# A change to a kernel

A Trainium2 kernel in raw Bass. Each change is traced through the code before it is run; then its result is given, and at the end why.

## The inputs

From the reference program:

~~~python
kernel_name = 'mk_cond_resid_d4_seqx_r2_c4d35f'
~~~

The reference program's inputs, by name, type and shape:

~~~text
x: float32 [16, 512, 512]
cond_1024: float32 [16, 512]
L0_cond_W1: float32 [512, 512]
L0_cond_b1: float32 [512]
L0_cond_W2: float32 [512, 512]
L0_cond_b2: float32 [512]
L1_cond_Wx: float32 [512, 512]
L1_cond_Wh: float32 [512, 512]
L1_cond_b: float32 [512]
L2_cond_W_f: float32 [512, 512]
L2_cond_b_f: float32 [512]
L2_cond_W_i: float32 [512, 512]
L2_cond_b_i: float32 [512]
L2_cond_W_h: float32 [512, 512]
L2_cond_b_h: float32 [512]
L3_cond_base_layer: float32 [512, 512]
L3_cond_w1: float32 [512, 512]
L3_cond_b1: float32 [512]
L3_cond_w2: float32 [512, 8192]
L3_cond_b2: float32 [8192]
L3_cond_ln_g: float32 [512]
L3_cond_ln_b: float32 [512]
~~~

## The kernel

This version passes the check below. Parts that the changes do not touch are left out, as marked.

~~~python
import itertools
from contextlib import ExitStack
import concourse.bass as bass
from concourse import mybir
P = 128
B, T, D = 16, 512, 512
C = D // P
TS = 32
NBLK = T // TS
TOK = B * TS
RANK = 8
PADB = 32
PAIR = 2 * RANK
EPS2 = 1e-8
XT = 5
KINDS = "xfic"
# ... lines 17 to 23 left out
SEG = TS + 1
HALF = B // 2
# ... lines 26 to 29 left out
GM = 3 * C
CARRIED = 10
GROUPS = [("x", 0), ("x", 1), ("x", 2), ("x", 3), ("f", 0), ("i", 0), ("f", 1), ("i", 1), ("c", 0), ("f", 2), ("i", 2), ("c", 1),
# ... lines 33 to 46 left out
AHEAD = 4
JOINED = 3
def moved_up(table, kinds):
    out = {}
    for t, items in table.items():
        for item in items:
# ... lines 53 to 56 left out
            elif item[0] in kinds:
                at = (t if t >= CARRIED else t + TS) - AHEAD
                if at < TS:
                    out.setdefault(at, []).append((at + AHEAD, item))
# ... lines 61 to 68 left out
BY_DVE = 2 * TS
FIRST_REST = 8
def rest_at(first, gap=2):
    return {FIRST_REST + 16 * e + first + gap * m: (m, e + 1) for e in range(2) for m in range(C)}
REST_SHARES, REST_SCANS, REST_INFO = rest_at(0), rest_at(5), rest_at(8)
REST_FORGET, REST_TOTAL = rest_at(3), rest_at(6)
# ... lines 75 to 88 stand in the diff
BOUND_FIRST, BOUND_C, BOUND_STEP = 15, 30, 11
DVE_FIRST_EARLY = {BOUND_FIRST: [("zr", 0)], BOUND_C: [("zr", 1)]}
DVE_FIRST_LATE = {1: [("x11", 0), ("aw", 0, 0)], 2: [("hgT",), ("x11", 1), ("aw", 0, 1)], 3: [("x11", 2), ("aw", 0, 2)],
                  4: [("x11", 3), ("aw", 0, 3)], 5: [("aw", 1, 0), ("aw", 1, 1)], 6: [("aw", 1, 2), ("aw", 1, 3)], 7: [("aw", 2, 0), ("aw", 2, 1)],
# ... lines 93 to 99 left out
SUMS = C * 2 * B
def build(nc, a, out):
    with ExitStack() as ctx:
        def sb(name, shape, dt=F32):
            return ctx.enter_context(nc.sbuf_tensor(name, shape, dt))
        def ps(name, shape):
            return ctx.enter_context(nc.psum_tensor(name, shape, F32))
        def sem(name):
            return ctx.enter_context(nc.semaphore(name))
        x2_d, n_d = (nc.dram_tensor(s, [B, P, C, T], F32, kind="Internal").ap() for s in ("x2_d", "n_d"))
        xa_d = nc.dram_tensor("xa_d", [RANK, B, D], F32, kind="Internal").ap()
        xb_d = nc.dram_tensor("xb_d", [B, RANK, D], F32, kind="Internal").ap()
        xs_d = nc.dram_tensor("xs_d", [B, 2, RANK, D], F32, kind="Internal").ap()
        ident = sb("ident", [P, P])
        condT = sb("condT", [P, C, PADB])
        xt = [sb(f"xt{q}", [P, C, TOK]) for q in range(XT)]
        xw = [sb(f"xw{q}", [P, TS, C, B]) for q in range(2)]
        hbuf = sb("hbuf", [P, RING * OCT, C, B])
        whole = sb("wx_hi", [P, C, D], F32R), sb("wx_lo", [P, C, D], F32R)
# ... lines 119 to 122 left out
        wh_hi, wh_lo = (s[:].bitcast(F16).rearrange("p e (f d) -> p (e f) d", d=D) for s in scanS)
        with ExitStack() as early:
            late1, nst = (early.enter_context(nc.sbuf_tensor(name, [P, C, D], F32)) for name in ("late1", "nst"))
        x1hi, x1lo = sb("x1hi", [P, C, TOK], F32R), sb("x1lo", [P, C, TOK], F32R)
        x1h, x1l = sb("x1h", [P, C, TOK], F16), sb("x1l", [P, C, TOK], F16)
        with ExitStack() as early:
            stage1, stage2 = (early.enter_context(nc.sbuf_tensor(f"stage{e}", [P, C, D], F32)) for e in (1, 2))
        x2h, x2l = sb("x2h", [P, C, TOK], F16), sb("x2l", [P, C, TOK], F16)
        ys, xbt = sb("ys", [P, 2, D], F32R), sb("xbt", [P, 2, D], F32R)
        gates = sb("gates", [P, 6, TOK])
        fbuf, ibuf, rbuf = gates[:, 0:2], gates[:, 2:4], gates[:, 4:6]
# ... lines 134 to 141 left out
        pout = sb("pout", [P, C, B, SEG])
        hs = sb("hs", [P, C, 2, B], F16)
# ... lines 144 to 146 left out
        sbx, bias = bias6[:, 0, :], {k: bias6[:, n + 1, :] for n, k in enumerate("fic")}
        gain, offset = (bias6[:, n, :].unsqueeze(2).to_broadcast([P, C, B]) for n in (4, 5))
        whs, whr = sb("whs", [P, 4]), sb("whr", [1, 5])
        warm = sb("warm", [P, 1])
        three, amax = sb("three", [P, P], BF16), sb("amax", [P, 9, 5], BF16)
# ... lines 152 to 154 left out
        with ExitStack() as early:
            ae = early.enter_context(nc.sbuf_tensor("ae", [B, D], F32))
            sg, hg, aeT, hT = (early.enter_context(nc.sbuf_tensor(s, [P, P], F32)) for s in ("sg", "hg", "aeT", "hT"))
            aeT, hT = (s[:].rearrange("p (c b) -> p c b", c=C) for s in (aeT, hT))
        xa = sb("xa", [P, C, B, PAIR])
        xar = sb("xar", [P, D])
        hgT, zs = sb("hgT", [P, C, PADB]), sb("zs", [P, P])
        stat, ones = sb("stat", [B, 4]), sb("ones", [1, P])
        scale = sb("scale", [B, B])
# ... lines 164 to 183 stand in the diff
        lr = [rbuf[:, e, :].rearrange("p (r d) -> p r d", r=RANK) for e in range(2)]
        crow = xar[0:B, :]
        bhi, blo = whole
        braw = late1[:]
        xbraw, xbh, xbl = (xt[1][:, n, :] for n in range(3))
        nin = [chunked(xw[0]), late1[:]]
# ... lines 190 to 193 left out
        own = chunked(xw[1])
        spread_f, spread_i = (flat(s[:]).bitcast(F32).rearrange("p (e t) -> p e t", t=TOK) for s in (x1h, x1l))
        flast, ilast, rlast = ([s[:, m, :] if m < 2 else more[:, m - 2, :] for m in range(C)]
                               for s, more in ((fbuf, spread_f), (ibuf, spread_i), (rbuf, own[:, 0:2])))
        pz2, restart2 = own[:, 2, 0:B // 4 * SEG], own[:, 3, 0:B // 4 * SEG]
        cand = xt[(NBLK - 2) % XT]
        group = [slice(0, HALF), slice(HALF, HALF + B // 4), slice(HALF + B // 4, B)]
# ... lines 201 to 204 left out
        yp = [recb[:, 0:P], turned]
        obank = bank + [spare]
        def quarter(b, t):
            return obank[(NT * b + t) % len(obank)]
        (d_cond, d_w1, d_w2, d_wh, d_rows, d_crow, d_h1, d_bias, d_c2, d_f, d_i, d_c) = (
# ... lines 210 to 224 stand in the diff
        l_z = sem("l_z")
        d_xar, d_xb, d_xs, d_base, s_xat, s_xah, s_xal, s_xbh, s_xbl, s_b2, s_bh, s_bl = (
            sem("b_" + s) for s in "d_xar d_xb d_xs d_base s_xat s_xah s_xal s_xbh s_xbl s_b2 s_bh s_bl".split())
        d_e = {k: [sem(f"t_d_e{k}{q}") for q in range(2)] for k in "nx"}
        d_t = {k: [[sem(f"t_d_{k}{q}{h}") for h in range(2)] for q in range(2)] for k in "nx"}
        d_xbs, d_out = [sem(f"t_d_xbs{q}") for q in range(2)], [sem(f"t_d_out{t}") for t in range(NT)]
        (s_cb, s_nc, s_xc, s_one2, s_u, s_H, s_x3, s_x3h, s_x3l, s_pm, s_yp, s_yh, s_yf, s_yl, s_op, s_o, s_ol) = (
# ... lines 232 to 238 stand in the diff
            return h * C + m + 1
        def scanned(m, h):
            return 4 * C * (NBLK - 1) + rank(m, h) + (m + 1 if h == 0 else C)
        def final(m, h):
# ... lines 243 to 253 left out
        def _(sp):
# ... lines 255 to 268 left out
            def spill_half(kind, m, h):
                sp.wait_ge({"n": s_n, "x": s_X}[kind], final(m, h))
# ... lines 271 to 289 left out
            def factors_out(g):
                sp.wait_ge(s_lr, g + 1)
                for e in range(C):
                    src, d0 = lr[g % 2][e * PADB:e * PADB + B], (g % 2 * C + e) * (D // RANK)
                    dst = xa_d.rearrange("r b d -> b r d") if g < 2 else xb_d
                    sp.dma_start(dst[:, :, d0:d0 + D // RANK], src).then_inc(d_lr[g % 2], 16)
# ... lines 296 to 402 left out
            def load_factor(b):
# ... lines 404 to 406 left out
                else:
                    sp.wait_ge(s_c, C * NBLK)
# ... lines 409 to 419 left out
            for b in range(B):
# ... lines 421 to 427 left out
                if b + 2 in (HALF, HALF + B // 4):
                    for m in range(C):
                        sp.wait_ge(d_n[m], 16 * (NBLK + (1 if b + 2 == HALF else 2)))
                        sp.wait_ge(d_X[m], 16 * (NBLK + (1 if b + 2 == HALF else 2)))
# ... lines 432 to 436 left out
                if b + 3 in (HALF, HALF + B // 4):
                    for m in range(C):
                        spill_half("n", m, 1 if b + 3 == HALF else 2)
                        spill_half("x", m, 1 if b + 3 == HALF else 2)
# ... lines 441 to 443 left out
                sp.dma_start(out[B - 1, t * P:(t + 1) * P, :], oout[t]).then_inc(d_out[t], 16)
            for t in range(NT):
                sp.wait_ge(d_out[t], 16 * B)
        @block.tensor
# ... lines 448 to 458 stand in the diff
                    bound(35, 1, amax[:, 3:4, :], 7 * C)
                elif 0 < j and j + 2 < NBLK and t == BOUND_STEP:
# ... lines 461 to 484 stand in the diff
                    if b == (2 if kind == "x" else 0):
                        pe.wait_ge(s_w3l, C * (KINDS.index(kind) + 1))
                whi, wlo = whole if kind == "x" and b < 2 else half[kind]
                ahi, alo = ((x1hi, x1lo) if b < 2 else (x1h, x1l)) if kind == "x" else (x2h, x2l)
                for e in range(lo, hi):
                    k, term = e // 3, e % 3
                    if n == C and j == NBLK - 1:
                        k, term = (e // 2, e % 2) if e < 2 * C else (e - 2 * C, 2)
                    w, act = ((whi, ahi), (wlo, ahi), (whi, alo))[term]
                    if n == C and term == 0:
# ... lines 495 to 501 stand in the diff
                g, k = u // C, u % C
                pe.wait_ge(d_ring[u % 3], 16 * (u // 3 + 1))
                if u == 0:
                    pe.wait_ge(s_turned, 4)
                if k == 0 and g >= 2:
                    pe.wait_ge(s_lr, g - 1)
                for e in range(C):
                    last = nc.tensor.matmul(lrp[g % 2][e * PADB:(e + 1) * PADB, :], hgT[:, k, :], ring[u % 3][:, e * D:(e + 1) * D],
# ... lines 510 to 520 left out
            def turn(src, dst):
                nc.tensor.transpose(dst, src[:], ident[:]).then_inc(s_turn, 1)
            def keep_clock_small(n):
                for _ in range(n):
                    nc.tensor.matmul(spare[:, 0:P], ident[:], ident[:], start=True, stop=True)
            def keep_clock_first(n):
                for k in range(n):
                    nc.tensor.matmul(bank[0][:], whole[0][:, k, 0:P], whole[1][:, k, :], start=True, stop=True)
            def keep_clock_wide(n):
                for k in range(n):
                    nc.tensor.matmul(bank[0][:], half["f"][0][:, k % C, 0:P], half["i"][0][:, k % C, :], start=True, stop=True)
# ... lines 532 to 542 left out
            pe.wait_ge(s_turned, 1)
# ... lines 544 to 548 left out
            for e, k in ((0, 0), (0, 1), (1, 0), (1, 1), (0, 2), (0, 3), (1, 2), (1, 3)):
                pe.wait_ge(s_x1h, k + 1)
                pe.wait_ge((s_wxh, s_wxl)[e], k + 1)
                for m in range(C):
                    nc.tensor.matmul(bank[m][:], whole[e][:, k, m * P:(m + 1) * P], x1hi[:, k, :], start=(k == 0 and e == 0), stop=False)
                if (e, k) == (0, 3):
                    pe.wait_ge(s_ae, 1)
                    for c in range(C):
                        last = nc.tensor.matmul(cols[:, c, :], cent[:, c * P:(c + 1) * P], scale[:], start=True, stop=True)
                    last.then_inc(s_cols, 1)
                elif (e, k) == (1, 2):
                    pe.wait_ge(s_mx, 1)
                    pe.wait_ge(s_turned, 2)
# ... lines 562 to 569 left out
            pe.wait_ge(s_x1l, C)
            for m in range(C):
                for k in range(C):
                    last = nc.tensor.matmul(bank[m][:], whole[0][:, k, m * P:(m + 1) * P], x1lo[:, k, :], start=False, stop=(k == C - 1))
                last.then_inc(s_xp, 1)
                if m == 1:
# ... lines 576 to 594 stand in the diff
                for t in range(TS):
                    step(j, t)
                    if j + 1 < NBLK:
                        for e in range(t * QUOTA, (t + 1) * QUOTA):
                            group_part(e // GM, e % GM, e % GM + 1, j)
                    else:
# ... lines 601 to 623 stand in the diff
                    if n == 0:
                        pe.wait_ge(s_x2h, C * b + k + 1)
                    for e, w in enumerate(half[kind]):
                        nc.tensor.matmul(bank[n % C][:], w[:, k, m * P:(m + 1) * P], x2h[:, k, :], start=(k == 0 and e == 0), stop=False)
            def last_low(n):
                kind, m = LAST_GROUPS[n]
                for k in range(C):
                    if n == 0:
                        pe.wait_ge(s_lowd, k + 1)
                    last = nc.tensor.matmul(bank[n % C][:], half[kind][0][:, k, m * P:(m + 1) * P], x2l[:, k, :], start=False, stop=(k == C - 1))
                last.then_inc(made[kind], 1)
            keep_clock_wide(5)
# ... lines 636 to 644 left out
            def factor_products(b, m):
                q = b % 2
                pe.wait_ge(s_x3, C * b + m + 1)
                if m == 0:
                    if b:
                        pe.wait_ge(s_yf, b)
                    else:
                        pe.wait_ge(s_x3, C)
                        pe.wait_ge(s_xah, 1)
                        pe.wait_ge(s_xal, 1)
# ... lines 655 to 659 left out
            def chunk_products(b, m):
# ... lines 661 to 663 left out
                for t in range(NT):
# ... lines 665 to 668 left out
                    elif m == 0 and b:
                        pe.wait_ge(s_o, NT * b + t - len(bank))
# ... lines 671 to 676 left out
            for b in range(B):
# ... lines 678 to 685 left out
                for y, rows in ((ysh, PAIR), (ysl, RANK)):
# ... lines 687 to 692 left out
                    for m in range(C):
                        factor_products(b + 1, m)
        @block.scalar
        def _(act):
# ... lines 697 to 708 stand in the diff
                o = (TS * j + t) // OCT
# ... lines 710 to 716 stand in the diff
            def x1_high(q, m):
                act.wait_ge(s_x1, C * q + m + 1)
                if q and q != 2:
                    act.wait_ge(s_xp, C * q)
                nc.scalar.copy((x1hi if q < 2 else x1h)[:, m, :], xt[q % XT][:, m, :]).then_inc(s_x1h, 1)
            def input_products(q, m):
                act.wait_ge(s_xp, C * q + m + 1)
                if q >= 2 and m == 0:
# ... lines 725 to 731 stand in the diff
                if b:
                    act.wait_ge(s_c, C * b)
                else:
                    act.wait_ge(s_hyp, C * C)
                    act.wait_ge(s_up, C + m + 1)
                nc.scalar.copy(x2h[:, m, :], xt[b % XT][:, m, :]).then_inc(s_x2h, 1)
            def gate(b, kind, m, n):
                act.wait_ge(made[kind], C * b + m + 1)
                if kind == "f" and m == 0:
                    act.wait_ge(s_bd, known(b) if b > 2 else 8)
                scale = gscale[:, b, KINDS.index(kind):KINDS.index(kind) + 1]
                if C * b + m >= 2 and not (b == NBLK - 1 and m >= 2):
                    act.wait_ge(s_g if kind == "f" else s_n, C * b + m - 1)
                if kind == "i":
                    to = ibuf[:, m % 2, :] if b + 1 < NBLK else ilast[m]
                    nc.scalar.activation(to, bank[n % C][:], ACT.Sigmoid, bias=bias["i"][:, m:m + 1], scale=scale).then_inc(s_is, 1)
                elif b + 1 == NBLK:
# ... lines 749 to 758 stand in the diff
                    act.wait_ge(s_S, 4 * (C * (b - 1) + m + 1))
                    act.wait_ge(s_P, 2 * (C * (b - 1) + m + 1))
                else:
                    act.wait_ge(s_zero, 2)
                nc.scalar.activation(gst[:, m, :, 1:SEG], fbuf[:, m % 2, :].rearrange("p (b t) -> p b t", t=TS), ACT.Copy, bias=EPS2).then_inc(s_g, 1)
            def total_share(b, m):
# ... lines 765 to 767 left out
                nc.scalar.activation(left[:, m, :, b - 1], sfx[:, m % 2, :, 1], ACT.Copy, scale=sup[:, C - 1:C]).then_inc(s_t, 1)
            def forget_half(m, h):
                act.wait_ge(s_fr, final(m, h))
                act.wait_ge(s_S, 4 * (C * (last - 1) + m + 1))
                act.wait_ge(s_P, 2 * (C * (last - 1) + m + 1))
                nc.scalar.activation(gst[:, m, group[h], 1:SEG], flast[m][:, side[h]].rearrange("p (b t) -> p b t", t=TS),
                                     ACT.Copy, bias=EPS2).then_inc(s_g, 1)
            def total_half(m, h):
                act.wait_ge(s_S, scanned(m, h))
                nc.scalar.activation(left[:, m, group[h], last - 1], sfx[:, m % 2, group[h], 1], ACT.Copy, scale=sup[:, C - 1:C]).then_inc(s_t, 1)
            def weight_up(n):
# ... lines 779 to 781 left out
                act.wait_ge(s_bd, 4 if k + 1 < len(KINDS) else 12)
                piece = raw[KINDS[k]][:, m, :]
                nc.scalar.activation(piece, piece, ACT.Copy, scale=sup[:, k:k + 1]).then_inc(s_ws, 1)
            def block_up(q, m):
                if q:
                    act.wait_ge(s_x1l, 2 * C)
                else:
                    act.wait_ge(s_x2, C)
                nc.scalar.activation(xt[q][:, m, :], xt[q][:, m, :], ACT.Copy, scale=sup[:, C + q:C + q + 1]).then_inc(s_up, 1)
            def weight_high(n):
                act.wait_ge(s_ws, n + 1)
# ... lines 793 to 799 left out
            nc.scalar.dma_start(bias6[:], a["bias"]).then_inc(d_bias, 16)
            def wx_high(k):
                act.wait_ge(d_wx[k], 16)
                nc.scalar.copy(whole[0][:, k, :], wx[:, k, :]).then_inc(s_wxh, 1)
            act.wait_ge(s_z, 1)
            nc.scalar.activation(sg[:], z, ACT.Sigmoid).then_inc(s_sg, 1)
# ... lines 806 to 810 left out
            nc.scalar.activation(sg[:], z, ACT.Sigmoid).then_inc(s_sg, 1)
# ... lines 812 to 979 left out
        def _(pool):
# ... lines 981 to 1098 left out
            for m in range(C):
                at = slice(m * P, (m + 1) * P)
# ... lines 1101 to 1197 left out
        def _(dve):
            def x1_gated(q, m):
                dve.wait_ge(d_x[m], 16 * (q + 1))
                if q >= 2 and m == 0:
                    dve.wait_ge(s_bd, known(q) - 3 if q > 2 else 5)
                xs = xt[q % XT][:, m, :].rearrange("p (b t) -> p b t", t=TS)
                gate = gate2 if q < 2 else gate2s
                nc.vector.tensor_tensor(xs, xs, gate[:, m, :].unsqueeze(2).to_broadcast([P, B, TS]), ALU.mult).then_inc(s_x1, 1)
            def greatest(src, to):
                nc.vector.tensor_reduce(to, src, axis=AX.X, op=ALU.max, apply_absolute_value=True).then_inc(s_am, 1)
            def greatest_x(q, m):
                if q < 2:
                    dve.wait_ge(s_x1, C * q + m + 1)
# ... lines 1211 to 1218 left out
            def summed(g, at, n):
                nc.vector.tensor_reduce(total[:, 0:n], bounds[:, at:at + 5 * n].rearrange("p (n e) -> p n e", e=5), axis=AX.X, op=ALU.add).then_inc(s_bd, 1)
            def powers(g, lo, hi):
                part = total[:, 0:hi - lo]
                dve.wait_ge(s_bd, 8 * g + 1)
                nc.vector.tensor_scalar(part.bitcast(I32), part.bitcast(I32), 0x7F800000, None, ALU.bitwise_and).then_inc(s_bd, 1)
                dve.wait_ge(s_bd, 8 * g + 2)
                nc.vector.tensor_scalar(inv[:, lo:hi], part, LOW, TOP, ALU.mult, ALU.min).then_inc(s_bd, 1)
                dve.wait_ge(s_bd, 8 * g + 3)
                nc.vector.tensor_scalar(sup[:, lo:hi].bitcast(I32), inv[:, lo:hi].bitcast(I32), -1, 254 << 23, ALU.mult, ALU.add).then_inc(s_bd, 1)
                dve.wait_ge(s_bd, 8 * g + 4)
            def scaled_gate(q):
                nc.vector.tensor_scalar(gate2s, gate2, sup[:, C + q:C + q + 1], None, ALU.mult).then_inc(s_bd, 1)
            def outer(to, by_kind, by_block):
                shape = [P, 3, C]
                nc.vector.tensor_tensor(to, by_kind.unsqueeze(1).to_broadcast(shape), by_block.unsqueeze(2).to_broadcast(shape), ALU.mult).then_inc(s_bd, 1)
            def first_scales():
                nc.vector.tensor_scalar(inv[:, 0:1], inv[:, 0:1], whs[:, 2:3], None, ALU.mult).then_inc(s_bd, 1)
                dve.wait_ge(s_bd, 6)
                outer(gscale[:, 0:3, :], inv[:, 0:C], inv[:, C:C + 3])
                nc.vector.tensor_tensor(ratio[:, 1:3], inv[:, C:C + 2], sup[:, C + 1:C + 3], ALU.mult).then_inc(s_bd, 1)
            def info_scales():
                powers(1, C - 1, C)
                nc.vector.tensor_scalar(cwide[:], bias["c"], sup[:, C - 1:C], None, ALU.mult).then_inc(s_bd, 1)
                dve.wait_ge(s_bd, 13)
                outer(cbias[:, 0:3, :], cwide[:], sup[:, C:C + 3])
                nc.vector.tensor_copy(ratio[:, 0:1], sup[:, C:C + 1]).then_inc(s_bd, 2)
            def block_scales(q):
                nc.vector.tensor_scalar(gscale[:, q, :], inv[:, 0:C], inv[:, C + q:C + q + 1], None, ALU.mult).then_inc(s_bd, 1)
                nc.vector.tensor_scalar(cbias[:, q, :], cwide[:], sup[:, C + q:C + q + 1], None, ALU.mult).then_inc(s_bd, 1)
                nc.vector.tensor_tensor(ratio[:, q:q + 1], inv[:, C + q - 1:C + q], sup[:, C + q:C + q + 1], ALU.mult).then_inc(s_bd, 1)
            def gate_sum(b, m):
                dve.wait_ge(s_fs, C * b + m + 1)
                dve.wait_ge(s_is, C * b + m + 1)
# ... lines 1253 to 1259 stand in the diff
                piece = rbuf[:, m % 2, e * PW:(e + n) * PW]
                nc.vector.reciprocal(piece, piece).then_inc(s_r, n)
            def new_info(b, m, n):
                dve.wait_ge(s_c, C * b + m + 1)
# ... lines 1264 to 1266 left out
                else:
                    dve.wait_ge(s_xp, 2 * C)
                if m == 0:
                    dve.wait_ge(s_bd, known(b))
                nc.vector.scalar_tensor_tensor(nst[:, m, :], bank[n % C][:], cbias[:, b, m:m + 1], ibuf[:, m % 2, :],
                                               ALU.add, ALU.mult).then_inc(s_n, 1)
            def carry(b, m, h):
                part = slice(h * HALF, (h + 1) * HALF)
# ... lines 1275 to 1277 left out
                if m == 0 and h == 0:
                    dve.wait_ge(s_bd, known(b))
                nc.vector.tensor_scalar(pz.rearrange("p (b t) -> p b t", t=SEG)[:, :, 0], src, ratio[:, b:b + 1], None, ALU.mult).then_inc(s_car, 1)
            def decay(b, m, h):
                part = slice(h * HALF, (h + 1) * HALF)
# ... lines 1283 to 1287 left out
                nc.vector.tensor_tensor_scan(dst, src, pz, 0.0, ALU.mult, ALU.add).then_inc(s_P, 1)
            def suffix(b, m, e):
                part = slice(e * B // 4, (e + 1) * B // 4)
                if e == 0:
                    dve.wait_ge(s_g, C * b + m + 1)
                    before, chunk = (b, m - 2) if m >= 2 else (b - 1, m + 2)
                    if before >= 0:
                        dve.wait_ge(s_vs, C * before + chunk + 1)
                    else:
                        dve.wait_ge(s_xp, 2 * C)
                        dve.wait_ge(s_zero, 7)
                    if before >= 1:
                        dve.wait_ge(s_t, C * (before - 1) + chunk + 1)
                dst, src = (s[:, part, :].rearrange("p b t -> p (b t)")[:, ::-1] for s in (sfx[:, m % 2], gst[:, m]))
                nc.vector.tensor_tensor_scan(dst, src, restart[:, ::-1], inv[:, C - 1:C], ALU.mult, ALU.add).then_inc(s_S, 1)
            def first_seed(n):
                if n > BY_DVE:
                    return
# ... lines 1306 to 1313 stand in the diff
                if kind == "x1":
                    if j + 2 < NBLK:
                        x1_gated(j + 2, m)
                elif kind in ("a", "b"):
# ... lines 1318 to 1330 left out
                elif b >= 0:
# ... lines 1332 to 1335 left out
                    elif kind == "n":
                        new_info(b, m, GROUPS.index(("c", m)))
# ... lines 1338 to 1341 left out
            def factors(g):
# ... lines 1343 to 1346 left out
                nc.vector.tensor_tensor(lr[g % 2], lrp[g % 2][:].rearrange("p (d r) -> p r d", r=RANK),
                                        c2s[:, g, :].rearrange("p (d r) -> p r d", r=RANK), ALU.add).then_inc(s_lr, 1)
            def first_work(item):
# ... lines 1350 to 1363 left out
                    scaled_gate(2)
                elif item[0] == "z2":
                    first_scales()
                elif item[0] == "z3":
                    info_scales()
                else:
                    dve.wait_ge(s_turn, 4)
                    nc.vector.tensor_copy(hgT[:].rearrange("p c b -> p (c b)"), z).then_inc(s_turned, 1)
            nc.vector.memset(hs[:], 0.0).then_inc(s_hs, 1)
            nc.vector.memset(aeT, 0.0)
            nc.vector.memset(three[:], 3.0)
            nc.vector.memset(amax[:, C - 1, 0:C], 0.0)
            nc.vector.memset(amax[:, 0:C, 4], WMIN)
            nc.vector.memset(amax[:, C:, 4], XMIN)
            dve.wait_ge(d_crow, 16)
            nc.vector.tensor_reduce(stat[:, 0:1], crow, axis=AX.X, op=ALU.add).then_inc(s_ln, 1)
            dve.wait_ge(s_sg, 1)
            nc.vector.tensor_tensor(hg[:], z, sg[:], ALU.mult).then_inc(s_v, 1)
            dve.wait_ge(s_ln, 1)
            nc.vector.scalar_tensor_tensor(cent[:], stat[:, 0:1].to_broadcast([B, D]), -1.0 / D, crow, ALU.mult, ALU.add).then_inc(s_ln, 1)
            dve.wait_ge(s_turn, 1)
            nc.vector.tensor_copy(hT.rearrange("p c b -> p (c b)"), turned).then_inc(s_turned, 1)
            dve.wait_ge(s_ln, 3)
            nc.vector.tensor_scalar(stat[:, 2:3], stat[:, 1:2], 1.0 / D, LN_EPS, ALU.mult, ALU.add).then_inc(s_ln, 1)
            dve.wait_ge(s_turn, 2)
            nc.vector.tensor_scalar(gate2, by_batch, 2.0, None, ALU.add).then_inc(s_turned, 1)
            dve.wait_ge(s_turned, 2)
# ... lines 1391 to 1397 left out
            nc.vector.tensor_scalar(scale[:], ident[0:B, 0:B], stat[:, 0:1], None, ALU.mult).then_inc(s_ae, 1)
# ... lines 1399 to 1404 left out
            nc.vector.tensor_tensor(aeT[:, :, 0:B], aeT[:, :, 0:B], offset, ALU.add).then_inc(s_colsT, 1)
# ... lines 1406 to 1413 left out
            nc.vector.tensor_scalar(whr[:, 1:2].bitcast(I32), whr[:, 0:1].bitcast(I32), -1, 254 << 23, ALU.mult, ALU.add).then_inc(s_wh, 1)
# ... lines 1415 to 1422 left out
            nc.vector.tensor_scalar(wh_hi, wh, whs[:, 2:3], None, ALU.mult).then_inc(s_wh, 1)
# ... lines 1424 to 1426 left out
            nc.vector.scalar_tensor_tensor(wh_lo, wh, whs[:, 2:3], wh_hi, ALU.mult, ALU.subtract).then_inc(s_wh, 1)
            dve.wait_ge(s_turn, 3)
            nc.vector.tensor_scalar(h0wh[:], by_batch, whs[:, 2:3], None, ALU.mult).then_inc(s_turned, 1)
            for m in range(C // 2, C):
                dve.wait_ge(s_xp, m + 1)
                nc.vector.tensor_scalar(xw[0][:, :, m, :].rearrange("p t b -> p b t"), bank[m][:].rearrange("p (b t) -> p b t", t=TS),
                                        whs[:, 2:3], sbx[:, m:m + 1], ALU.mult, ALU.add).then_inc(s_xw, 1)
            dve.wait_ge(s_xw, C)
            dve.wait_ge(s_turned, 3)
            for j in range(NBLK):
                for t in range(TS):
# ... lines 1438 to 1450 stand in the diff
                        for item in DVE_FIRST_EARLY.get(t, []):
                            first_work(item)
                    elif j + 1 == NBLK:
                        for at, item in DVE_EARLY_LAST.get(t, []):
                            work(j, at, item)
                    else:
                        for item in DVE_EARLY.get(t, []):
                            if j > 1 or item[0] != "a":
# ... lines 1459 to 1464 stand in the diff
                    elif j + 1 == NBLK:
                        for at, item in DVE_LATE_LAST.get(t, []):
                            work(j, at, item)
                    else:
# ... lines 1469 to 1481 left out
                    if j == 1 and t == 8:
                        for m in range(2):
                            greatest_x(3, m)
                    if j == NBLK - 2 and 9 <= t < 9 + C:
# ... lines 1486 to 1492 stand in the diff
                        nc.vector.memset(gst[:, :, :, 0], 0.0).then_inc(s_zero, 1)
                        nc.vector.memset(restart, 0.0).then_inc(s_zero, 1)
                        dve.wait_ge(s_zero, 3)
                        nc.vector.tensor_copy(restart.rearrange("p (b t) -> p b t", t=SEG)[:, :, 0],
                                              inv[:, C - 1:C].to_broadcast([P, B // 4])).then_inc(s_zero, 1)
# ... lines 1498 to 1500 left out
            def hidden(k):
                b, m = k // C, k % C
                dve.wait_ge(s_u, k + 1)
                total = aux[:] if b else recb[:]
                if k:
                    dve.wait_ge(s_x3, k)
                else:
                    dve.wait_ge(s_one2, 2)
                    dve.wait_ge(s_rec, T)
                if b < 2:
                    loaded(dve, "n", k)
                nc.vector.tensor_tensor_scan(total, konst[:], nin[b % 2][:, m, :], 0.0, ALU.mult, ALU.add).then_inc(s_H, 1)
                loaded(dve, "x", k)
                dve.wait_ge(s_H, k + 1)
                nc.vector.tensor_tensor(xin[b % 2][:, m, :], xin[b % 2][:, m, :], total, ALU.add).then_inc(s_x3, 1)
# ... lines 1516 to 1520 left out
            def last_sum(m, h):
                dve.wait_ge(s_fs, C * last + m + 1)
                dve.wait_ge(s_is, C * last + m + 1)
                if h == 0 and m == 0:
                    dve.wait_ge(s_in, C * last)
                    dve.wait_ge(s_fr, C * last)
                nc.vector.scalar_tensor_tensor(rlast[m][:, side[h]], flast[m][:, side[h]], EPS2, ilast[m][:, side[h]],
                                               ALU.add, ALU.add).then_inc(s_gs, 1)
            def last_recip(m, h):
                dve.wait_ge(s_gs, final(m, h))
                nc.vector.reciprocal(rlast[m][:, side[h]], rlast[m][:, side[h]]).then_inc(s_r, 1)
            def last_share(m, h):
                dve.wait_ge(s_r, PIECES * C * (NBLK - 1) + rank(m, h))
# ... lines 1534 to 1538 left out
            def later(m, h):
# ... lines 1540 to 1546 left out
                for e in range(0, group[h].stop - group[h].start, B // 4):
                    part = slice(group[h].start + e, group[h].start + e + B // 4)
                    dst, src = (s[:, part, :].rearrange("p b t -> p (b t)")[:, ::-1] for s in (sfx[:, m % 2], gst[:, m]))
                    nc.vector.tensor_tensor_scan(dst, src, (restart2 if h else restart)[:, ::-1], inv[:, C - 1:C], ALU.mult, ALU.add).then_inc(s_S, 1)
# ... lines 1551 to 1568 left out
            def last_info(m, h):
                dve.wait_ge(s_vs, final(m, h))
                dve.wait_ge(d_n[m], 16 * last)
                to, share = nst[:, m, side[h]], ilast[m][:, side[h]]
# ... lines 1573 to 1667 left out
~~~

## The check

Each version is built for the chip and then run in the instruction-level simulator with its race detector on. The run must end, and the outputs must be finite and agree with the reference within bounds. A version can fail by a data race, a semaphore race, a deadlock, NaN or inf, wrong values, a read of memory that it has not written, or a refusal by the build. The simulator fills memory that was never written with NaN and refuses most reads of bytes that still belong to an earlier tile.

## Change 1, to the kernel above

~~~diff
--- before.py
+++ after.py
@@ -75,14 +75,14 @@
 REST_PRODUCT, REST_LATER = rest_at(4), rest_at(9)
 UNITS = {3 + (9 * u + 4) // 5: u for u in range(4 * C)}
 X_FIRST = 6
-X_COUNT = [0 if t < X_FIRST or t in UNITS else 5 if t in (6, 10, 15, 19) else 4 for t in range(30)]
-X_CUTS = list(itertools.accumulate(X_COUNT, initial=0))
+X_COUNT = [0 if t < X_FIRST else 1 if t in UNITS else 4 for t in range(27)]
+X_CUTS = [min(n, C * GM) for n in itertools.accumulate(X_COUNT, initial=0)]
 X_DONE = [next(t for t in range(len(X_COUNT)) if X_CUTS[t + 1] >= GM * (m + 1)) for m in range(C)]
 ACT_FIRST = {2: [("x1h1", 0)], 3: [("x1h1", 1)], 4: [("x1h1", 2)], 5: [("x1h1", 3)], 12: [("x", 0)],
-             17: [("u", 0), ("w", 0)], 18: [("u", 1), ("w", 1)], 19: [("x", 1), ("u", 2)], 20: [("w", 2), ("x1h", 0)], 21: [("u", 3), ("w", 3)],
-             22: [("x1h", 1), ("x1h", 2)], 23: [("x1h", 3), ("u", 4)], 24: [("x", 2), ("w", 4)], 25: [("u", 5), ("w", 5)], 26: [("u", 6), ("w", 6)],
-             27: [("u", 7), ("w", 7)], 28: [("up1", 0), ("up1", 1)], 29: [("up1", 2), ("up1", 3)], 30: [("x", 3), ("u", 8)], 31: [("w", 8), ("u", 9)]}
-ACT_SECOND = {0: [("w", 9), ("u", 10)], 1: [("w", 10), ("u", 11)], 2: [("up0", 0), ("x2h", 0)], 3: [("x", 0), ("up0", 1)], 4: [("x", 1), ("x2h", 1)],
+             16: [("x", 1)], 17: [("u", 0), ("w", 0)], 18: [("u", 1), ("w", 1)], 19: [("u", 2), ("w", 2)], 20: [("x1h", 0), ("u", 3)], 21: [("w", 3)],
+             22: [("x", 2)], 23: [("x1h", 1), ("x1h", 2)], 24: [("x1h", 3), ("u", 4)], 25: [("w", 4), ("u", 5)], 26: [("w", 5), ("u", 6)],
+             27: [("w", 6), ("u", 7)], 28: [("x", 3)], 29: [("w", 7), ("up1", 0)], 30: [("up1", 1), ("up1", 2)], 31: [("up1", 3), ("u", 8), ("w", 8)]}
+ACT_SECOND = {0: [("u", 9), ("w", 9), ("u", 10)], 1: [("w", 10), ("u", 11)], 2: [("up0", 0), ("x2h", 0)], 3: [("x", 0), ("up0", 1)], 4: [("x", 1), ("x2h", 1)],
               5: [("up0", 2), ("x2h", 2)], 6: [("x", 2), ("up0", 3)], 7: [("x2h", 3), ("w", 11)], 8: [("x", 3), ("u", 12)], 9: [("w", 12), ("u", 13)],
               10: [("f", 0)], 11: [("w", 13), ("u", 14)], 12: [("i", 0), ("w", 14)], 13: [("u", 15), ("w", 15)], 14: [("f", 1)], 15: [("x1h", 0)]}
 ACT_SECOND.update({t: items for t, items in ACT_WORK.items() if t > 15})
@@ -164,20 +164,19 @@
         sfx, left, fresh = sb("sfx", [P, 2, B, SEG]), sb("left", [P, C, B, NBLK]), sb("fresh", [P, B, NBLK])
         recb, aux, spare, konst = ps("recb", [P, TOK]), ps("aux", [P, TOK]), ps("spare", [P, TOK]), ps("konst", [P, TOK])
         bank = [ps(f"bank{i}", [P, TOK]) for i in range(4)]
-        sums = [recb[:, e * SUMS:(e + 1) * SUMS].rearrange("p (c a b) -> p c a b", c=C, a=2) for e in range(2)]
+        sums = [s[:, 0:SUMS].rearrange("p (c a b) -> p c a b", c=C, a=2) for s in (recb, aux)]
         turned = recb[:, 2 * P:3 * P]
         by_batch = turned.rearrange("p (c b) -> p c b", c=C)[:, :, 0:B]
         peak, spread = recb[0:1, 3 * P:4 * P], recb[:, C * 2 * B:C * 2 * B + 4]
         z, z3 = aux[:, 0:P], spare[:, 0:P]
         cols = spare[:, P:P + C * B].rearrange("p (c b) -> p c b", c=C)
-        xat = aux[:].rearrange("p (c r b) -> p c r b", c=C, r=RANK)
-        lrp = [aux, spare]
+        xat = bank[1][:].rearrange("p (c r b) -> p c r b", c=C, r=RANK)
+        lrp = [bank[2], bank[3]]
         hps, gate2, gate2s = (konst[:, e * C * B:(e + 1) * C * B].rearrange("p (c b) -> p c b", c=C) for e in range(3))
-        bounds = recb[:, 3 * P:4 * P]
-        halves = recb[:, 2 * P:2 * P + 2]
+        zt = spare[:, 0:P]
         restart = spare[:, HALF * SEG:(HALF + B // 4) * SEG]
-        fps = aux[:]
         pz = spare[:, 0:HALF * SEG]
+        bounds = spare[:, (HALF + B // 4) * SEG:TOK]
         w1T, w2T, w1h, wx, wh = stage1[:], chunked(xw[1]), xt[2][:], xt[4][:], gates[:, 0:C]
         raw = {"x": wx, "f": xt[3][:], "i": rawi[:], "c": xt[4][:]}
         ring = [flat(stage2[:]), flat(stage1[:]), flat(gates[:, 0:C])]
@@ -210,15 +209,15 @@
             sem("p_" + s) for s in "d_cond d_w1 d_w2 d_wh d_rows d_crow d_h1 d_bias d_c2 d_f d_i d_c".split())
         d_wx = [sem(f"p_d_wx{k}") for k in range(C)]
         d_raw = {"f": d_f, "i": d_i, "c": d_c}
-        s_am, s_bd, s_ws, s_up, s_hx, s_tok = (sem("v_" + s) for s in "s_am s_bd s_ws s_up s_hx s_tok".split())
+        s_am, s_bd, s_ws, s_up, s_hx, s_tok, s_seedv = (sem("v_" + s) for s in "s_am s_bd s_ws s_up s_hx s_tok s_seedv".split())
         d_ring, d_lr = [sem(f"p_d_ring{e}") for e in range(3)], [sem(f"p_d_lr{e}") for e in range(2)]
         (s_id, s_one, s_cols, s_colsT, s_z, s_zc, s_v, s_sg, s_turn, s_turned, s_ln, s_ae, s_mx, s_amx, s_wh, s_bc, s_wxh, s_wxl, s_w3h, s_w3l,
          s_hyp, s_lr) = (
             sem("p_" + s) for s in ("s_id s_one s_cols s_colsT s_z s_zc s_v s_sg s_turn s_turned s_ln s_ae s_mx s_amx s_wh s_bc s_wxh s_wxl s_w3h s_w3l "
                                     "s_hyp s_lr").split())
-        (s_x1, s_x1h, s_x1l, s_xp, s_xw, s_rec, s_halves, s_seed, s_pre, s_h, s_hb, s_hs, s_x2, s_x2h, s_x2l, s_lowd, s_f, s_i, s_c, s_fs, s_is, s_gs, s_r, s_fr,
+        (s_x1, s_x1h, s_x1l, s_xp, s_xw, s_rec, s_seed, s_pre, s_h, s_hb, s_hs, s_x2, s_x2h, s_x2l, s_lowd, s_f, s_i, s_c, s_fs, s_is, s_gs, s_r, s_fr,
          s_in, s_g, s_n, s_zero, s_car, s_P, s_X) = (
-            sem("r_" + s) for s in ("s_x1 s_x1h s_x1l s_xp s_xw s_rec s_halves s_seed s_pre s_h s_hb s_hs s_x2 s_x2h s_x2l s_lowd s_f s_i s_c s_fs s_is s_gs s_r s_fr "
+            sem("r_" + s) for s in ("s_x1 s_x1h s_x1l s_xp s_xw s_rec s_seed s_pre s_h s_hb s_hs s_x2 s_x2h s_x2l s_lowd s_f s_i s_c s_fs s_is s_gs s_r s_fr "
                                     "s_in s_g s_n s_zero s_car s_P s_X").split())
         d_x, d_n, d_X = ([sem(f"r_d_{s}{m}") for m in range(C)] for s in ("x", "n", "X"))
         s_S, s_t, s_vs, s_F = (sem("u_" + s) for s in "s_S s_t s_vs s_F".split())
@@ -232,7 +231,7 @@
             sem("t_" + s) for s in "s_cb s_nc s_xc s_one2 s_u s_H s_x3 s_x3h s_x3l s_pm s_yp s_yh s_yf s_yl s_op s_o s_ol".split())
         made = {"x": s_xp, "f": s_f, "i": s_i, "c": s_c}
         def emptied(kind):
-            return {"x": s_xw, "f": s_fs, "i": s_is, "c": s_n}[kind]
+            return {"x": s_xw, "f": s_gs, "i": s_is, "c": s_n}[kind]
         def known(q):
             return 8 * max(2, q)
         def rank(m, h):
@@ -448,11 +447,19 @@
         def _(pe):
             def bound(at, n, entries, seen):
                 pe.wait_ge(s_am, seen)
-                nc.tensor.matmul(bounds[:, at:at + 5 * n], three[:], entries.rearrange("p n e -> p (n e)"), start=False, stop=True, skip_group_check=True)
+                nc.tensor.matmul(bounds[:, at:at + 5 * n], three[:], entries.rearrange("p n e -> p (n e)"), start=True, stop=True)
             def step(j, t):
-                pe.wait_ge(s_hs, TS * j + t + 1)
-                if TS * j + t > BY_DVE:
-                    pe.wait_ge(s_seed, TS * j + t - BY_DVE)
+                n = TS * j + t
+                pe.wait_ge(s_h, 2 * n - 1)
+                if n > BY_DVE:
+                    pe.wait_ge(s_seed, n - BY_DVE)
+                else:
+                    pe.wait_ge(s_seedv, n)
+                for k in range(C):
+                    for m in range(C):
+                        nc.tensor.matmul(sums[t % 2][:, m, 0, :], wh_lo[:, k, m * P:(m + 1) * P], hs[:, k, 0, :],
+                                         start=False, stop=False, skip_group_check=True)
+                pe.wait_ge(s_hs, n + 1)
                 if j == 0 and t == BOUND_FIRST:
                     bound(0, 7, amax[:, 0:7, :], 6 * C)
                 elif j == 0 and t == BOUND_C:
@@ -461,24 +468,31 @@
                     bound(30 + 5 * j + 5, 1, amax[:, 7 + j % 2:8 + j % 2, :], C * (j + 7))
                 for k in range(C):
                     for m in range(C):
-                        for w in (wh_hi, wh_lo):
-                            last = nc.tensor.matmul(sums[t % 2][:, m].rearrange("p a b -> p (a b)"), w[:, k, m * P:(m + 1) * P],
-                                                    hs[:, k].rearrange("p a b -> p (a b)"), start=False, stop=(k == C - 1), skip_group_check=True)
+                        last = nc.tensor.matmul(sums[t % 2][:, m].rearrange("p a b -> p (a b)"), wh_hi[:, k, m * P:(m + 1) * P],
+                                                hs[:, k].rearrange("p a b -> p (a b)"), start=False, stop=(k == C - 1), skip_group_check=True)
                 last.then_inc(s_rec, 1)
             def bank_free(j, n):
                 if n >= C and (GROUPS[n - C][0] != "x" or j + 1 < NBLK):
                     kind, m = GROUPS[n - C]
                     pe.wait_ge(emptied(kind), C * (j + 1 if kind == "x" else j - 1) + m + 1)
-                elif j <= 1:
-                    pe.wait_ge(s_xw, C * j + n + 1 if j else C)
+                elif j == 0:
+                    pe.wait_ge(s_xw, C + n - 1 if n >= 2 else C)
+                elif j == 1:
+                    if n < 2:
+                        pe.wait_ge(s_xw, C + n + 3)
+                    else:
+                        pe.wait_ge(s_lr, n + 1)
                 else:
                     kind, m = GROUPS[3 * C + n % C]
                     pe.wait_ge(emptied(kind), C * (j - 2) + m + 1)
             def group_part(n, lo, hi, j):
                 kind, m = GROUPS[n]
                 b = j + 1 if kind == "x" else j - 1
+                to = bank[n % (C if j else 2)]
                 if lo == 0:
                     bank_free(j, n)
+                    if j == NBLK - 1 and n == C + 1:
+                        pe.wait_ge(s_xal, 1)
                     if kind == "x":
                         pe.wait_ge(s_x1h, C * (b + 1))
                         pe.wait_ge(s_x1l, C * (b + 1))
@@ -495,7 +509,7 @@
                         pe.wait_ge(s_x2h, C * b + k + 1)
                     elif n == C and term == 2:
                         pe.wait_ge(s_x2l, C * b + k + 1)
-                    last = nc.tensor.matmul(bank[n % C][:], w[:, k, m * P:(m + 1) * P], act[:, k, :], start=(e == 0), stop=(e == GM - 1))
+                    last = nc.tensor.matmul(to[:], w[:, k, m * P:(m + 1) * P], act[:, k, :], start=(e == 0), stop=(e == GM - 1))
                 if hi == GM:
                     last.then_inc(made[kind], 1)
             def factor_piece(u):
@@ -576,19 +590,20 @@
                     pe.wait_ge(s_zc, 1)
                     turn(zs, turned)
             pe.wait_ge(s_turned, 3)
-            nc.tensor.matmul(recb[:, 0:2 * SUMS], whole[0][:, 0, 0:P], x1hi[:, 0, 0:2 * SUMS], start=True, stop=True).then_inc(s_rec, 1)
+            nc.tensor.matmul(recb[:, 0:SUMS], whole[0][:, 0, 0:P], x1hi[:, 0, 0:SUMS], start=True, stop=True)
+            nc.tensor.matmul(aux[:, 0:SUMS], whole[0][:, 0, 0:P], x1hi[:, 0, 0:SUMS], start=True, stop=True).then_inc(s_rec, 1)
             pe.wait_ge(s_sg, 3)
             pe.wait_ge(s_wh, 9)
             for t in range(TS):
                 if t:
                     step(0, t)
                 if t == 1:
-                    turn(hg, z)
+                    turn(hg, zt)
                 if t < len(X_COUNT):
                     for e in range(X_CUTS[t], X_CUTS[t + 1]):
                         group_part(e // GM, e % GM, e % GM + 1, 0)
                 if t and t < X_FIRST:
-                    keep_clock_first(1 if t in UNITS else 4)
+                    keep_clock_first(1 if t in UNITS else 3)
                 if t in UNITS:
                     factor_piece(UNITS[t])
             for j in range(1, NBLK):
@@ -601,23 +616,24 @@
                         if t < C * GM // QUOTA - AHEAD:
                             if t == 0:
                                 pe.wait_ge(emptied("f"), C * (j - 1))
-                            keep_clock_wide(5)
+                            keep_clock_wide(3)
                         for e in range(max(C * GM, (t + AHEAD) * QUOTA), min(len(GROUPS) * GM, (t + AHEAD + 1) * QUOTA)):
                             group_part(e // GM, e % GM, e % GM + 1, j)
                         if t >= TS - AHEAD:
                             if t == TS - AHEAD:
                                 pe.wait_ge(emptied("f"), C * j)
-                            keep_clock_wide(5)
+                            keep_clock_wide(3)
                     if j == NBLK - 1 and t == 2:
                         pe.wait_ge(d_xar, 16)
-                        pe.wait_ge(s_gs, C * (j - 1))
+                        pe.wait_ge(emptied("i"), C * (j - 1))
                         for c in range(C):
                             last = nc.tensor.transpose(xat[:, c].rearrange("p r b -> p (r b)"), xar[:, c * P:(c + 1) * P], ident[:])
                         last.then_inc(s_xat, 1)
             b = NBLK - 1
             def last_free(n):
                 before, chunk = GROUPS[3 * C + n] if n < C else LAST_GROUPS[n - C]
-                pe.wait_ge(emptied(before), C * (b - 1 if n < C else b) + chunk + 1)
+                read = s_fs if n >= C and before == "f" else emptied(before)
+                pe.wait_ge(read, C * (b - 1 if n < C else b) + chunk + 1)
             def last_high(n):
                 kind, m = LAST_GROUPS[n]
                 for k in range(C):
@@ -697,12 +713,10 @@
             unscale = act.alloc_register("unscale")
             last = NBLK - 1
             def seed(n):
-                if n <= BY_DVE or n == T:
+                if n <= BY_DVE or n >= T:
                     return
                 if n % TS == 0:
                     act.wait_ge(s_xw, C * (n // TS + 1))
-                if n < T - 2 * TS and (n - 1) % TS == BOUND_STEP:
-                    act.wait_ge(s_bd, 8 * (n // TS + 1) + 1)
                 gate = xw[n // TS % 2][:, n % TS].unsqueeze(2).to_broadcast([P, C, 2, B])
                 nc.scalar.activation(sums[n % 2], gate, ACT.Copy, scale=0.5).then_inc(s_seed, 1)
             def tanh(j, t):
@@ -710,7 +724,7 @@
                 act.wait_ge(s_pre, TS * j + t + 1)
                 nc.scalar.activation(hs[:, :, 0, :], pre[t % 2][:], ACT.Tanh, scale=unscale).then_inc(s_h, 1)
                 nc.scalar.activation(hps, pre[t % 2][:], ACT.Tanh, scale=unscale).then_inc(s_h, 1)
-                seed(TS * j + t + 1)
+                seed(TS * j + t + 2)
                 if t % OCT == 0 and o >= RING:
                     act.wait_ge(s_x2, o - RING + 1)
                 nc.scalar.activation(hbuf[:, t % (RING * OCT)], pre[t % 2][:], ACT.Tanh, scale=unscale).then_inc(s_hb, 1)
@@ -725,7 +739,7 @@
                     if q >= 4:
                         act.wait_ge(s_seed, TS * (q - 1) - 1 - BY_DVE)
                     act.wait_ge(s_bd, known(q) if q > 2 else 8)
-                nc.scalar.activation(xw[q % 2][:, :, m, :].rearrange("p t b -> p b t"), bank[m][:].rearrange("p (b t) -> p b t", t=TS),
+                nc.scalar.activation(xw[q % 2][:, :, m, :].rearrange("p t b -> p b t"), bank[m % 2 if q == 1 else m][:].rearrange("p (b t) -> p b t", t=TS),
                                      ACT.Identity, bias=sbx[:, m:m + 1], scale=whs[:, 2:3] if q < 2 else gscale[:, q, 0:1]).then_inc(s_xw, 1)
             def x2_high(b, m):
                 act.wait_ge(s_x2, C * (b + 1))
@@ -749,10 +763,7 @@
                     nc.scalar.activation(flast[m], bank[n % C][:], ACT.Sigmoid, bias=bias["f"][:, m:m + 1], scale=scale).then_inc(s_fs, 1)
                 else:
                     nc.scalar.activation(fbuf[:, m % 2, :], bank[n % C][:], ACT.Sigmoid, bias=bias["f"][:, m:m + 1], scale=scale)
-                    act.wait_ge(s_gs, C * b + m) if C * b + m else act.wait_ge(s_lr, C)
-                    if b == NBLK - 2 and m == 0:
-                        act.wait_ge(s_xal, 1)
-                    nc.scalar.activation(fps, bank[n % C][:], ACT.Sigmoid, bias=bias["f"][:, m:m + 1], scale=scale).then_inc(s_fs, 1)
+                    nc.scalar.activation(bank[n % C][:], bank[n % C][:], ACT.Sigmoid, bias=bias["f"][:, m:m + 1], scale=scale).then_inc(s_fs, 1)
             def forget_share(b, m):
                 act.wait_ge(s_fr, C * b + m + 1)
                 if b:
@@ -1253,7 +1264,7 @@
                 if C * b + m >= 2:
                     dve.wait_ge(s_in, C * b + m - 1)
                     dve.wait_ge(s_fr, C * b + m - 1)
-                nc.vector.scalar_tensor_tensor(rbuf[:, m % 2, :], fps, EPS2, ibuf[:, m % 2, :], ALU.add, ALU.add).then_inc(s_gs, 1)
+                nc.vector.scalar_tensor_tensor(rbuf[:, m % 2, :], bank[GROUPS.index(("f", m)) % C][:], EPS2, ibuf[:, m % 2, :], ALU.add, ALU.add).then_inc(s_gs, 1)
             def recip(b, m, e, n=1):
                 if e == 0:
                     dve.wait_ge(s_gs, C * b + m + 1)
@@ -1306,8 +1317,9 @@
                 if n % TS == 0:
                     dve.wait_ge(s_xw, C * (n // TS + 1))
                 gate = xw[n // TS % 2][:, n % TS].unsqueeze(2).to_broadcast([P, C, 2, B])
-                keep = halves.unsqueeze(1).unsqueeze(3).to_broadcast([P, C, 2, B])
-                nc.vector.tensor_tensor(sums[n % 2], gate, keep, ALU.mult)
+                if n > 2:
+                    dve.wait_ge(s_pre, n - 1)
+                nc.vector.tensor_scalar(sums[n % 2], gate, 0.5, None, ALU.mult).then_inc(s_seedv, 1)
             def work(j, t, item):
                 kind, m = item[0], item[1]
                 b = (TS * j + t - CARRIED) // TS - 1
@@ -1438,13 +1450,10 @@
                     if j == 0 and t == 0:
                         nc.vector.tensor_tensor(pre[0][:], xw[0][:, 0], h0wh[:], ALU.add).then_inc(s_pre, 1)
                         dve.wait_ge(s_rec, 1)
-                        nc.vector.memset(halves[:, 0:1], 1.0)
-                        nc.vector.memset(halves[:, 1:2], 0.0).then_inc(s_halves, 1)
-                        dve.wait_ge(s_halves, 1)
+                        first_seed(1)
                     else:
                         dve.wait_ge(s_rec, TS * j + t + 1)
                         nc.vector.tensor_reduce(pre[t % 2][:], sums[t % 2].rearrange("p c a b -> p c b a"), axis=AX.X, op=ALU.add).then_inc(s_pre, 1)
-                    first_seed(TS * j + t + 1)
                     if j == 2 and t == 3:
                         greatest_x(4, 0)
                     if j == 0:
@@ -1459,6 +1468,7 @@
                                 work(j, t, item)
                     dve.wait_ge(s_h, 2 * (TS * j + t) + 2)
                     nc.vector.tensor_tensor(hs[:, :, 1, :], hps, hs[:, :, 0, :], ALU.subtract).then_inc(s_hs, 1)
+                    first_seed(TS * j + t + 2)
                     if j == 0:
                         for item in DVE_FIRST_LATE.get(t, []):
                             first_work(item)
@@ -1486,7 +1496,7 @@
                         for e in (t - 9,):
                             part = slice(e * PADB, (e + 1) * PADB)
                             nc.vector.tensor_copy(itok[part, :], inv[part, C:].rearrange("p (t e) -> p t e", e=C)[:, :, e]).then_inc(s_tok, 1)
-                    if j == 1 and t == 10:
+                    if j == 1 and t == 13:
                         nc.vector.memset(pz, 0.0).then_inc(s_zero, 1)
                         for e in range(2):
                             dve.wait_ge(d_lr[e], 16 * C * 2)
~~~

### Trace

Step 1. The diff in order.
- Tables: `X_COUNT`, `X_CUTS` and the ACT tables of blocks 0 and 1.
- PSUM: `sums` becomes columns 0:128 of `recb` and of `aux`; `xat` moves to `bank[1]`; `lrp` to `bank[2]`, `bank[3]`; `bounds` to `spare` from column 396; `halves` and `fps` go; `zt = spare[:, 0:P]` is new.
- Semaphores: `s_seedv` added, `s_halves` removed; `emptied("f")` becomes `s_gs`.
- PE: `bound` uses `start=True`; `step` issues the low products before the `s_hs` wait; `bank_free` and `to` change; two starting matmuls; `turn(hg, zt)`; fewer clock keepers; a new wait before `xat`; `last_free` reads `s_fs` for f.
- ACT: seeds two steps ahead, without the `s_bd` wait; x from `bank[m % 2]` for q=1; the f gate is written in place in its bank.
- DVE: `gate_sum` reads the bank; `first_seed` scales by 0.5 and increments; its call moves after `s_hs`, for n+2; the memsets of `pz` and `restart` move to j=1, t=13.

Step 2. The tables. `UNITS` is 3, 5, 7, 9, 11, 12, 14, 16, 18, 20, 21, 23, 25, 27, 29, 30. From t=6 to 26 there are ten trips of 4 and eleven of 1, 51 in all, cut to 48 = C*GM. The cuts reach 12 at t=10, 24 at t=15, 36 at t=20 and 48 at t=26. ACT reads x at 12, 16, 22 and 28, each after its group. The sum is enough, and `min` prevents a fifth group.

Step 3. Banks in block 0. `to` alternates bank 0 and 1. Group 2 begins at t=15 (entry 24) and waits `s_xw` ≥ 5, given by ("x", 0) at 12. Group 3 begins at entry 36, t=20, and waits 6, given by ("x", 1) at 16. In block 1, n=0 and 1 wait 7 and 8; n=2 and 3 wait `s_lr` 3 and 4, the last reads of `bank[2]` and `bank[3]` by `factors`. The ACT index `m % 2 if q == 1` agrees with the PE target. These accesses are ordered.

Step 4. The accumulation bits. The two starting matmuls cover columns 0:128 of `recb` and `aux`. The Trainium skill, "PSUM — Partial Sum Buffer", says that `first_mm` clears a bank's bits and sets those of the written columns, and that VectorE and ScalarE writes leave them. So DVE's 0.5 seed in 0:128 is added to. `bound` with `start=True` now clears only `spare`, where no running sum lives. Its highest column is 30+5*13+5+5 = 105, inside 116.

Step 5. Do the seed counts close? Step 1 waits `s_seedv` ≥ 1 from `first_seed(1)` at t=0. Step 2 waits 2, from `first_seed(2)` after the t=0 `s_hs`. Step 64 waits 64, the last DVE seed. Step 65 waits `s_seed` ≥ 1 from `seed(65)`, issued in `tanh` at n=63. Step 511 waits 447, the number of ACT seeds from 65 to 511. The old contents of `sums[n % 2]` are reduced at n-2, and `s_pre` ≥ n-1 covers that reduction. Step n waits `s_h` ≥ 2n-1, which is the first tanh of step n-1. The low products read only `hs[:, k, 0, :]`, which that tanh writes. No deadlock here.

Step 6. `seed` of n=32k now waits `s_xw` on ACT's own queue at t=30. For block 1, DVE does it, and ACT's ("x", 3) stands at t=28. For later blocks `ACT_WORK` is left out, so this is not decided.

Step 7. The moved scratch `z`. PE now has `turn(hg, zt)`, into `spare[:, 0:P]`. Who reads `zt`? The name is new, so left-out unchanged code cannot use it, and the diff has no other use. The unchanged branch of `first_work` is:
`dve.wait_ge(s_turn, 4)`
`nc.vector.tensor_copy(hgT[:].rearrange("p c b -> p (c b)"), z)`
and `z` is still `aux[:, 0:P]`. SUMS = 4*2*16 = 128 = P, so `z` is exactly `sums[1]`. `hgT` thus takes recurrence sums in place of the transposed `hg`.

Step 8. Is that read at least ordered against writers of `aux`? `DVE_FIRST_LATE` puts `("hgT",)` at t=2, after the t=2 increment of `s_hs`. The t=0, 1 and 2 increments with the initial memset make `s_hs` = 4. PE at `step(0, 3)` writes `sums[1]`, the same bytes.
- Low products wait `s_h` ≥ 5 (the first tanh of t=2) and `s_seedv` ≥ 3 (`first_seed(3)`, issued at t=1).
- High products wait `s_hs` ≥ 4, met before the copy is issued.
PE's first wait on `s_turned` 4 is in `factor_piece(0)`, called at t=3 after `step(0, 3)`. The bound wait does not apply at t=3, and group parts begin at t=6. No printed wait puts the copy before these writes. The copy's `s_turn` ≥ 4 is met by the transpose at t=1 and says nothing of step 3. A VectorE read and TensorE writes on one bank and the same bytes are therefore unordered; the skill's PSUM page names that pairing as a collision too.

Step 9. Could DVE's own order help? DVE's next wait on PE is `s_rec` ≥ 4 at t=3, after the copy. That orders the later reduction only. The race stays open.

Step 10. The in-place gate. ACT first writes `fbuf` from the bank, then the bank onto itself; `s_fs` follows, DVE reads under `s_fs`, and `emptied("f")` = `s_gs` holds PE back. For the last block, ACT writes `flast` and leaves the bank, so `last_free` with `s_fs` suffices. ACT may read and write PSUM in fp32, and `gate_sum` has one PSUM input. These are legal.

Step 11. `bounds` beside `pz` and `restart` in `spare`. In block 1 the memsets at t=13 come after the bound of t=11. In later blocks, a bound matmul after `s_hs` at step 11 may meet a DVE scan reading `pz` or `restart`. The DVE tables are left out; that one stays undecided. `xat` in `bank[1]` waits on `emptied("i")`, while the bank's preceding group is also in a left-out line.

Step 12. Weighing. The missed reader of `z` gives two faults: an unordered read of `aux` against PE's step 3, met in the first block, and wrong factors from `hgT`, seen only when outputs are compared. With the race detector on, the race should be reported first. The forecast is a failure by a data race at the `hgT` copy, with wrong values as the second candidate.

Verdict before the run: it fails with a data race (chance of passing: 3 in 100).

### Result

The version failed with a data race.

~~~text
PsumBankConflict: PSUM bank conflict (core 0): DVE READ(aux) and the earlier PE WRITE(aux) both use PSUM bank 1, partitions 0-31, and nothing orders them: the earlier instruction is PE instruction #242 and engine DVE is only synchronized with PE instructions through #223.
Prior Instruction I-1276 :  PE Matmult out=[dt.float32@aux_set+96:[[512, 128], [1, 16]]] in=[dt.float16@hs_set+96:[[128, 128], [1, 16]], dt.float16@scanS1_set+1920:[[2048, 128], [1, 128]]] start_tensor_calc=False stop_tensor_calc=False tile_size=(128, 128) tile_position=(0, 0) 
Current Instruction I-30548 : DVE TensorCopy wait:S[p_s_turn]>=4 out=[dt.float32@hgT_set:[[128, 128], [1, 128]]] in=[dt.float32@aux_set:[[512, 128], [1, 128]]]  update:S[p_s_turned]++1
~~~

## Trying a fix

Steps 7 and 8 found this: the DVE TensorCopy into `hgT` still reads `z`, `aux[:, 0:P]`, and PE #242 is a low product of `step(0, 3)` into `aux`, while DVE is synchronized with PE only through #223. The copy has to read `zt`, where `turn(hg, zt)` writes.

~~~diff
--- before.py
+++ after.py
@@ -1381,5 +1381,5 @@
                 else:
                     dve.wait_ge(s_turn, 4)
-                    nc.vector.tensor_copy(hgT[:].rearrange("p c b -> p (c b)"), z).then_inc(s_turned, 1)
+                    nc.vector.tensor_copy(hgT[:].rearrange("p c b -> p (c b)"), zt).then_inc(s_turned, 1)
             nc.vector.memset(hs[:], 0.0).then_inc(s_hs, 1)
             nc.vector.memset(aeT, 0.0)
~~~

The copy now reads the transpose in `spare` under `s_turn` >= 4, and PE's next printed write to `spare` is the bound of step 15, after `factor_piece` has waited `s_turned` 4. `hgT` then holds the right values and `aux` has no stray reader. The remaining risk is a fault that the race hid: a later bound at step 11 against a scan reading `pz` or `restart`, or a seed wait in the left-out tables. Passing is more likely than not. Chance of passing: 77 in 100.

The patched version passed the check.

The run confirms the forecast: with the copy reading `zt`, the check passes and no later fault shows; the patched version was not run on a chip. The patch cures the fault by reading where the transpose writes. It adds no wait and gives up no overlap and no part of the change. The scans beside `bounds` and the seed waits rest on left-out tables, and the pass shows only that the check meets no fault there.

## Why change 1 failed

The rule comes from the message and the PSUM page: accesses of two engines to one bank and quadrant need ordering. Before the change `sums` lay in `recb`, and the first later product aimed at `aux` through `lrp[0]` came after `pe.wait_ge(s_turned, 4)`, which the copy's own increment meets. A chip can be harmed: the page says that accesses which overlap in time raise `PSUM_COLLISION` and spoil reads.

The trace in hindsight. The forecast before the first run was right, and steps 7 and 8 decide the case. Step 3 is false at "Group 3 begins at entry 36, t=20": by step 2's own tables the cuts are 35 to 36 at t=20, so entry 36 issues at t=21; the `s_xw` ≥ 6 wait still closes. Step 4 is off by one: 105 is the end of the last bound's range, and its highest column is 104, still inside 116. Step 6 is false in giving every seed after block 1 to ACT: n=64 is not above `BY_DVE`, so DVE makes the first seed of block 2 too. Steps 6 and 11 left `ACT_WORK`, the DVE tables and the `xat` predecessor open on left-out lines. The patched version keeps those lines and passes, so the check meets no fault there; that pass settles nothing for a chip. The wrong factors of step 12, a second effect of the same line, are absent from the patched version.

To carry over. When a PSUM scratch view moves and its old bank is given to another use, list every reader of the old name, including those outside the diff, and check both whose data it reads and which wait orders it against the bank's new writers.
